# A change to a kernel

A Trainium2 kernel in raw Bass. Each change is traced through the code before it is run; then its result is given, and at the end why.

## The inputs

From the reference program:

~~~python
kernel_name = 'mk_vit_tower_d2_tok_img768_r4_172b73'
~~~

The reference program's inputs, by name, type and shape:

~~~text
x: float32 [128, 3, 64, 64]
L0_tok_ln_gamma: float32 [3840]
L0_tok_ln_beta: float32 [3840]
L0_tok_W: float32 [192, 3840]
L0_tok_b: float32 [192]
L0_attn_w_qkv: float32 [576, 192]
L0_attn_b_qkv: float32 [576]
L0_attn_w_proj: float32 [192, 192]
L0_attn_b_proj: float32 [192]
L0_ffn_gate_w: float32 [192, 4]
L0_ffn_gate_b: float32 [4]
L0_ffn_gate_center: float32 [4]
L0_ffn_w1: float32 [4, 192, 768]
L0_ffn_b1: float32 [4, 768]
L0_ffn_w2: float32 [4, 768, 192]
L0_ffn_b2: float32 [4, 192]
L1_attn_w_key: float32 [512, 192]
L1_attn_w_value: float32 [512, 192]
L1_attn_w_query: float32 [512, 192]
L1_attn_w_gate: float32 [8, 192]
L1_attn_w_out: float32 [192, 512]
L1_ffn_w_fc: float32 [192, 6144]
L1_ffn_w_proj: float32 [6144, 192]
L1_ffn_w_gate: float32 [192, 8]
~~~

## The kernel

This version passes the check below. Parts that the changes do not touch are left out, as marked.

~~~python
from contextlib import ExitStack
import concourse.bass as bass
from concourse import mybir
F32 = mybir.dt.float32
BF16 = mybir.dt.bfloat16
I32 = mybir.dt.int32
I16 = mybir.dt.int16
U32 = mybir.dt.uint32
ALU = mybir.AluOpType
ACT = mybir.ActivationFunctionType
AX = mybir.AxisListType
IMGS, CH, SIDE = 128, 3, 64
# ... lines 13 to 62 left out
def build(nc, x_strips, x_blocks, tok_w, tok_w_un, tok_gb, tok_b, consts, qkv_w, qkv_b, proj_w, proj_b,
          gate0_w, gate0_b, ffn0_a, ffn0_b, ffn0_2, ffn0_b2, lin_q, lin_kT, lin_vT, lin_oT, lin_gT,
          gate1_w, ffn1_a, ffn1_b, ffn1_2, rows0, rows1, made0, made1, out):
    with ExitStack() as ctx:
# ... lines 67 to 69 left out
        def sem(name):
            if name not in sems:
                sems[name] = ctx.enter_context(nc.semaphore(name))
            return sems[name]
# ... lines 74 to 275 left out
        def _(sp):
# ... lines 277 to 306 left out
            for c in range(2):
                sp.dma_start(wnat[0:96, 5 + c, :], proj_w[96 * c:96 * c + 96, :]).then_inc(sem("wnat_in"), 16)
            for c in range(2):
                sp.dma_start(proj_b_col[:, c:c + 1], proj_b[:, 96 * c:96 * c + 96].rearrange("o a -> a o")).then_inc(sem("bias_in"), 16)
            sp.dma_start(b1_rows[:], ffn0_b[K1:K1 + 1, :].rearrange("o (a b) -> (o a) b", b=128)).then_inc(sem("bias_in"), 16)
            sp.dma_start(gate_w0[0][:], gate0_w[0:128, :]).then_inc(sem("gate_in"), 16)
            sp.dma_start(gate_w1[0][0:K1], gate0_w[128:DIM, :]).then_inc(sem("gate_in"), 16)
            sp.dma_start(gate_b[:], gate0_w[DIM:DIM + 1, :].to_broadcast([128, E0])).then_inc(sem("gate_in"), 16)
            sp.dma_start(gate_c[:], gate0_b.to_broadcast([128, E0])).then_inc(sem("gate_in"), 16)
            sp.dma_start(gate_w0[1][:], gate1_w[0:128, :]).then_inc(sem("gate_in"), 16)
            sp.dma_start(gate_w1[1][0:K1], gate1_w[128:DIM, :]).then_inc(sem("gate_in"), 16)
            sp.wait_ge(sem("cst_in"), 32)
            sp.dma_start(made0[TOKS:TOKS + 128 * TILES0, :].rearrange("(k p) c -> p k c", p=128),
                         cst[:, C_ID:C_ID + DIM].unsqueeze(1).to_broadcast([128, TILES0, DIM])).then_inc(sem("made_set"), 16)
            sp.wait_ge(sem("pool_set"), 2)
            sp.dma_start(made1[0:2 * TOKS, :].rearrange("(k p) c -> p k c", p=128),
                         pbc[:, 0, :].unsqueeze(1).to_broadcast([128, 2 * NTOK, DIM])).then_inc(sem("made_set"), 16)
            def rows_out(F):
                for i in range(4):
                    sp.wait_ge(sem("xn_act"), 4 * (1 + F["n"]) + i + 1)
                    sp.dma_start(F["src"].rearrange("(b t) c -> b t c", t=NTOK)[:, 4 * i:4 * i + 4, :],
                                 xn[:, 4 * i:4 * i + 4, :]).then_inc(sem(f"rows_out{F['n']}"), 16)
            def weights_of(F, u, e):
                sp.dma_start(w_up[:, u, 0:HID], F["w1a"][:, bass.ds(e, HID)]).then_inc(sem(f"up_in{u}"), 16)
                for half in range(2):
                    sp.dma_start(w_up[64 * half:64 * half + 64, u, HID:UPW],
                                 F["w1b"][0:K1, bass.ds(e + half * (HID // 2), HID // 2)]).then_inc(sem(f"up_in{u}"), 16)
            def up_weights(F):
                n = F["n"]
                sp.wait_ge(sem(f"tiles_ready{n}"), 1)
                sp.wait_ge(sem(f"x_ps{n}"), 3)
                for k in range(min(F["E"], 6), F["tiles"]):
                    if k >= 6:
                        sp.wait_ge(sem(f"a_ps{n}"), 2 * (k - 5))
                    if n and k == 12:
                        late_set()
                    weights_of(F, k % 6, sp.value_load(te_i[0:1, 0, k:k + 1], min_val=0, max_val=HID * (F["E"] - 1)))
            def late_set():
                sp.wait_ge(sem("shares"), 1)
                sp.dma_start(shares[0:2 * TOKS, :].rearrange("(p k) c -> p (k c)", p=128),
                             pk[:].rearrange("p t s -> p (t s)")).then_inc(sem("shares_out"), 16)
                sp.wait_ge(sem("pool_set"), 6)
                sp.dma_start(late[0:TOKS + 128, :].rearrange("(k p) c -> p k c", p=128),
                             pbc[:, 0, :].unsqueeze(1).to_broadcast([128, NTOK + 1, DIM])).then_inc(sem("made_set"), 16)
            def outputs_in(F):
                n = F["n"]
                for u in range(3):
                    sp.wait_ge(sem(f"y_st{n}{u}"), 16 * ((F["tiles"] - LATE * n + 2 - u) // 3))
                made = F["made"][0:F["sel"] * TOKS, :].rearrange("(b r) c -> b r c", b=IMGS)
                pieces = 8 if n else 4
                per = F["sel"] * NTOK // pieces
                for i in range(pieces):
                    r = slice(per * i, per * (i + 1))
                    sp.dma_start(got[n][:, r, :], made[:, r, :]).then_inc(sem(f"back_{i}"), 16)
            sp.wait_ge(sem("wTr_ready"), 4)
            sp.dma_start(F0["w2"], ffn0_2).then_inc(sem("ffn_in0"), 16)
            sp.dma_start(b2_all, ffn0_b2.to_broadcast([128, E0 * DIM])).then_inc(sem("ffn_in0"), 16)
            sp.wait_ge(sem("o_ps"), 4)
            for k in range(E0):
                weights_of(F0, k, HID * k)
            for c in range(2):
                sp.wait_ge(sem("h_row"), c + 1)
                sp.dma_start(made0[0:TOKS, :].rearrange("(b t) c -> b t c", t=NTOK)[:, 8 * c:8 * c + 8, :],
                             h[:, 8 * c:8 * c + 8, :]).then_inc(sem("made_set"), 16)
            rows_out(F0)
            up_weights(F0)
            for dst, src in ((wqn, lin_q), (wkT0, lin_kT[0:128]), (wkT1[0:K1], lin_kT[128:DIM]), (wvT0, lin_vT[0:128]),
                             (wvT1[0:K1], lin_vT[128:DIM]), (woT, lin_oT), (wgT0, lin_gT[0:128]), (wgT1[0:K1], lin_gT[128:DIM])):
                sp.dma_start(dst, src).then_inc(sem("lin_in"), 16)
            outputs_in(F0)
            for k in range(6):
                sp.wait_ge(sem("a_ps0"), 2 * (TILES0 - (TILES0 - 1 - k) % 6))
                weights_of(F1, k, HID * k)
            for e in range(0, E1, 2):
                a, b = e * HCH * DIM, (e + 2) * HCH * DIM
                sp.dma_start(F1["w2"][:, a:b], ffn1_2[:, a:b]).then_inc(sem("ffn_in1"), 16)
            rows_out(F1)
            up_weights(F1)
            outputs_in(F1)
            for u in range(3):
                sp.wait_ge(sem(f"y_st1{u}"), 16 * ((TILES1 + 2 - u) // 3))
            for i in range(4):
                r = slice(4 * i, 4 * i + 4)
                sp.dma_start(got_late[:, r, :], late[0:TOKS, :].rearrange("(b t) c -> b t c", t=NTOK)[:, r, :]).then_inc(sem(f"back_{i}"), 16)
            for i, (a, b) in enumerate(STORES):
                sp.wait_ge(sem("h_final"), i + 1)
                sp.dma_start(out[:, a:b, :], h[:, a:b, :]).then_inc(sem("out_done"), 16)
            sp.wait_ge(sem("out_done"), 16 * len(STORES))
        @block.gpsimd
        def _(pool):
            steps = [0]
            def link(ins):
                steps[0] += 1
                ins.then_inc(sem("pool_step"), 1)
                pool.wait_ge(sem("pool_step"), steps[0])
            pool.memset(xT1[K1:128, :], 1.0).then_inc(sem("pool_set"), 1)
            pool.wait_ge(sem("pool_set"), 1)
            link(pool.memset(wnat[96:128, 5:7, :], 0.0))
            link(pool.memset(pbc[:, 0, :], 0.0))
            for w in gate_w1:
                pool.memset(w[K1:128], 0.0).then_inc(sem("pool_set"), 1)
            pool.memset(wnat[64:128, 4, :], 0.0).then_inc(sem("pool_set"), 1)
            pool.wait_ge(sem("pool_set"), 4)
            pool.wait_ge(sem("w_row"), 1)
            for n, (P, b) in enumerate(TRIPLES + [(None, 0), (None, 1)]):
                half = slice(3 * (n % 2), 3 * (n % 2) + 3)
                if n < 8:
                    k = w_chunk(P, b)
                    if n < 2:
                        link(pool.tensor_copy(sum_g[:, half], wg[:, k:k + 3, :]))
                    else:
                        link(pool.tensor_tensor(sum_g[:, half], sum_g[:, half], wg[:, k:k + 3, :], ALU.add))
                if n >= 2:
                    pool.wait_ge(sem("beta_scaled"), n + 1)
                    pool.tensor_tensor(sum_b[:, half], sum_b[:, half], prod[:, half], ALU.add).then_inc(sem("beta_added"), 1)
            pool.wait_ge(sem("beta_added"), 8)
            for s in (sum_g, sum_b):
                link(pool.tensor_tensor(s[:, 0:3, :], s[:, 0:3, :], s[:, 3:6, :], ALU.add))
                link(pool.tensor_tensor(s[:, 0, :], s[:, 0, :], s[:, 1, :], ALU.add))
                pool.tensor_tensor(s[:, 0, :], s[:, 0, :], s[:, 2, :], ALU.add).then_inc(sem("w_sums"), 1)
            pool.wait_ge(sem("o_ps"), 4)
            pool.memset(aqT1[K1:K1 + 3], 1.0).then_inc(sem("pool_set"), 1)
            def exchange(F):
                n, N = F["n"], F["tiles"]
                def load(k):
                    pool.indirect_dma_start(sx[:, k % 6], None, F["src"],
                                            bass.IndirectOffsetOnAxis(from_i[:, k:k + 1], 0)).then_inc(sem(f"sx_in{k % 6}"), 16)
                pool.wait_ge(sem(f"rows_out{n}"), 64)
                pool.wait_ge(sem("places"), 2 * n + 1)
                for k in range(10):
                    if k >= 6:
                        pool.wait_ge(sem(f"x_ps{n}"), k - 5)
                    load(k)
                pool.wait_ge(sem("places"), 2 * n + 2)
                pool.wait_ge(sem("made_set"), 64)
                for k in range(N - LATE * n):
                    pool.wait_ge(sem(f"y_out{n}"), k + 1)
                    pool.indirect_dma_start(F["made"], bass.IndirectOffsetOnAxis(to_i[:, k:k + 1], 0), yo[:, k % 3],
                                            None, compute_op=(ALU.add, ALU.bypass)[n]).then_inc(sem(f"y_st{n}{k % 3}"), 16)
                    if k + 10 < N:
                        pool.wait_ge(sem(f"x_ps{n}"), k + 5)
                        load(k + 10)
                    if n and k == 14:
                        pool.wait_ge(sem("shares_out"), 16)
                        for x in range(LATE):
                            pool.indirect_dma_start(share[:, x:x + 1], None, shares,
                                                    bass.IndirectOffsetOnAxis(to_i[:, N - LATE + x:N - LATE + x + 1], 0)
                                                    ).then_inc(sem("share_in"), 16)
            exchange(F0)
            pool.memset(pbc[:, 0, :], 0.0).then_inc(sem("pool_set"), 1)
            exchange(F1)
            pool.wait_ge(sem("made_set"), 80)
            for k in range(TILES1 - LATE, TILES1):
                pool.wait_ge(sem("y_out1"), k + 1)
                if k > TILES1 - LATE:
                    pool.wait_ge(sem(f"y_st1{(k - 1) % 3}"), 16 * ((k - 1) // 3 + 1))
                pool.indirect_dma_start(late, bass.IndirectOffsetOnAxis(late_i[:, k - TILES1 + LATE:k - TILES1 + LATE + 1], 0), yo[:, k % 3],
                                        None, compute_op=ALU.add).then_inc(sem(f"y_st1{k % 3}"), 16)
        @block.scalar
        def _(act):
            steps = [0]
            def link(ins):
                steps[0] += 1
                ins.then_inc(sem("act_step"), 1)
                act.wait_ge(sem("act_step"), steps[0])
            act.wait_ge(sem("gb_in"), 16)
# ... lines 473 to 1087 left out
        def _(dve):
# ... lines 1089 to 1521 left out
                                       by_expert(F), ALU.mult))
                link(dve.tensor_reduce(tot[:, 0:per], inc.rearrange("p (e s) -> p s e", e=E), AX.X, ALU.add))
                slot, tile, spot = (tot[:, x * per:x * per + per] for x in range(3))
                link(dve.tensor_scalar(tile, slot, 1 / 128, -0.49609375, ALU.mult, ALU.add))
                link(dve.tensor_scalar(tile, tile, ROUND, ROUND, ALU.add, ALU.subtract))
                link(dve.scalar_tensor_tensor(spot, tile, -128.0, slot, ALU.mult, ALU.add))
                hot = in_tile(F)
                wide = [128, per, N]
                dve.tensor_tensor(hot[:, :, 0, :], cst[:, C_TILE:C_TILE + N].unsqueeze(1).to_broadcast(wide),
                                  tile.unsqueeze(2).to_broadcast(wide), ALU.is_equal).then_inc(sem("hot"), 1)
                for c in range(per):
                    ins = dve.tensor_scalar(place[:, c, :], iota_bf[:], spot[:, c:c + 1], float(c + 1), ALU.is_equal, ALU.mult)
                    if c % 4 == 3:
                        ins.then_inc(sem("placed"), 1)
                tk = rt[0:1, 1280:1280 + (E - 1) * N].rearrange("p (e k) -> p e k", e=E - 1)
                link(dve.tensor_tensor(tk, cst[0:1, C_TILE:C_TILE + N].unsqueeze(1).to_broadcast([1, E - 1, N]),
                                       first[0:1, 1:E].unsqueeze(2).to_broadcast([1, E - 1, N]), ALU.is_gt))
                col, row, g = (rt[:, 256 + 40 * x:256 + 40 * x + N] for x in range(3))
                dve.wait_ge(sem("inverse_ps"), n + 1)
                link(dve.tensor_scalar(g, ps[:, 7, 0:N], 1.0, None, ALU.max))
                dve.tensor_scalar(col, ps[:, 7, 0:N], -1.0 - 0.5 * n, None, ALU.add)
                link(dve.reciprocal(g, g))
                link(dve.tensor_tensor(row, ps[:, 7, N:2 * N], g, ALU.mult))
                link(dve.scalar_tensor_tensor(row, row, float(per), col, ALU.mult, ALU.add))
                dve.tensor_scalar(from_i[:, 0:N], row, 1.0 / sel, 0.0, ALU.mult, ALU.max).then_inc(sem("places"), 1)
                link(dve.tensor_reduce(rt[0:1, 1600:1600 + N], tk.rearrange("p e k -> p k e"), AX.X, ALU.add))
                link(dve.tensor_tensor(rt[0:1, 1600:1600 + N], rt[0:1, 1600:1600 + N], own, ALU.add))
                dve.tensor_scalar(te_i[0:1, 0, 0:N], rt[0:1, 1600:1600 + N], float(HID), None, ALU.mult)
                if n == 0:
                    dve.tensor_scalar(te_i[0:1, 2, 0:N], rt[0:1, 1600:1600 + N], float(DIM), None, ALU.mult)
                    dve.tensor_scalar(te_i[0:1, 3, 0:N], rt[0:1, 1600:1600 + N], float(HCH), None, ALU.mult)
                dve.tensor_scalar(te_i[0:1, 1, 0:N], rt[0:1, 1600:1600 + N], float(HCH * DIM), None,
                                  ALU.mult).then_inc(sem(f"tiles_ready{n}"), 1)
                dump, none = rt[:, 1280:1280 + N], g
                pad = rt[:, 1324:1324 + LATE]
                link(dve.tensor_scalar(dump, cst[:, C_TILE:C_TILE + N], 128.0, cst[:, C_P + 1 + n:C_P + 2 + n], ALU.mult, ALU.add))
                link(dve.scalar_tensor_tensor(none, row, -0.75, dump, ALU.is_lt, ALU.mult))
                if n:
                    tail = slice(N - LATE, N)
                    link(dve.tensor_scalar(pad, row[:, tail], -0.75, cst[:, C_P + 1:C_P + 2], ALU.is_lt, ALU.mult))
                    dve.tensor_tensor(late_i[:], from_i[:, tail], pad, ALU.add)
                dve.scalar_tensor_tensor(to_i[:, 0:N], row, 0.5 * n, none, ALU.add, ALU.add).then_inc(sem("places"), 1)
                if n:
                    dve.wait_ge(sem("exp_out"), 2)
                    link(dve.tensor_scalar(c16, d16, 1.0, None, ALU.add))
                    link(dve.reciprocal(pk[:, :, 0], c16))
                    dve.tensor_tensor(pk[:, :, 1], d16, pk[:, :, 0], ALU.mult).then_inc(sem("shares"), 1)
            def weighted(start, end):
                for i in range(start, end):
                    dve.wait_ge(sem(f"back_{i}"), 32 if i < 4 else 16)
                    for s in range(2):
                        for t in range(2 * i, 2 * i + 2):
                            ins = dve.scalar_tensor_tensor(h[:, t, :], got[1][:, 2 * t + s, :], pk[:, t, s:s + 1], h[:, t, :], ALU.mult, ALU.add)
                        if s == 0:
                            link(ins)
                    ins.then_inc(sem("h_sum"), 1)
            def copies(F):
                n, N = F["n"], F["tiles"]
                def turned(k, u):
                    dve.wait_ge(sem(f"x_ps{n}"), k + 1)
                    at_least(dve, sem(f"a_ps{n}"), 2 * k - 10)
                    dve.tensor_copy(sT[:, u, 0:128], ps[:, 0, 0:128])
                    dve.tensor_copy(sT[0:64, u, 128:256], ps[0:64, 0, 128:256])
                    dve.tensor_copy(sT[64:128, u, 128:256], ps[0:64, 0, 128:256]).then_inc(sem(f"x_out{n}"), 1)
                def result(k, u, j):
                    if n == 0:
                        e = dve.value_load(te_i[0:1, 2, bass.ds(k, 1)], min_val=0, max_val=(E0 - 1) * DIM)
                    dve.wait_ge(sem(f"b_ps{n}"), k + 1)
                    at_least(dve, sem(f"y_st{n}{u % 3}"), 32 * j + 16 * (u // 3))
                    if n == 0:
                        ins = dve.tensor_tensor(yo[:, u % 3], ps[:, result_bank(k, N), 0:DIM], b2_all[:, bass.ds(e, DIM)], ALU.add)
                    elif isinstance(k, int) and k >= N - LATE:
                        x = k - N + LATE
                        ins = dve.tensor_scalar(yo[:, u % 3], ps[:, result_bank(k, N), 0:DIM], share[:, x:x + 1], None, ALU.mult)
                    else:
                        ins = dve.tensor_copy(yo[:, u % 3], ps[:, result_bank(k, N), 0:DIM])
                    ins.then_inc(sem(f"y_out{n}"), 1)
                def step(k, u, j):
                    for b in range(3):
                        if not isinstance(k, int) or k + 3 + b < N:
# ... lines 1602 to 1608 stand in the diff
                dve.wait_ge(sem(f"tiles_ready{n}"), 1)
                dve.wait_ge(sem(f"rows_out{n}"), 64)
                for k in range(3):
                    turned(k, k)
                triples_of(dve, N, step)
                if N % 3:
                    result(N - 1, (N - 1) % 6, (N - 1) // 6)
            layer_norms(ins)
            dve.wait_ge(sem("near_xn"), 5)
            route(F0)
            copies(F0)
            dve.wait_ge(sem("lin_in"), 128)
            dve.memset(k0bd, 0.0)
            dve.memset(v0bd, 0.0)
            dve.tensor_copy(wgx0, wgT0.unsqueeze(2).to_broadcast([128, 8, 16]))
            for w in (wkT1, wvT1, wgx1, first1):
                dve.memset(w[K1:128], 0.0)
            dve.tensor_copy(wgx1[0:K1], wgT1[0:K1].unsqueeze(2).to_broadcast([K1, 8, 16]))
            mean = ltmp[:, 16:20]
            link(dve.tensor_reduce(mean, wqn, AX.X, ALU.add))
            link(dve.tensor_scalar(mean, mean, -1 / DIM, None, ALU.mult))
            dve.tensor_tensor(wqn, wqn, mean.unsqueeze(2).to_broadcast([128, 4, DIM]), ALU.add).then_inc(sem("lin_set"), 1)
            for i in range(4):
                dve.wait_ge(sem(f"back_{i}"), 16)
                ins = ln_stats(4 * i, 4 * i + 4)
            layer_norms(ins)
            def plus_normed(start, end):
                for t in range(start, end):
                    ins = dve.tensor_scalar(h[:, t, :], h[:, t, :], stat[:, 448 + t:449 + t], stat[:, 480 + t:481 + t], ALU.mult, ALU.add)
                ins.then_inc(sem("h_plus"), 1)
            dve.wait_ge(sem("xT0_ready"), 12)
            dve.wait_ge(sem("xT1_ready"), 12)
            dve.wait_ge(sem("first_ps"), 1)
            fy, fm = ps[:, 6, 384:400], ps[:, 6, 400:416]
            dve.tensor_tensor(first0, xT0[:, 0::128], fy, ALU.mult)
            for n in range(2):
                r = slice(64 * n, 64 * n + 64)
                def odd(x):
                    return x.rearrange("p (m n j) -> p m n j", m=2, n=2)[:, :, n, :]
                ins = dve.tensor_tensor(odd(first1[0:K1]), odd(xT1[r, 0::128]), odd(fy[r]), ALU.mult)
            link(ins)
            dve.tensor_tensor(first0, first0, fm, ALU.add)
            dve.tensor_tensor(first1[0:K1], first1[0:K1], fm[0:K1], ALU.add).then_inc(sem("first_x"), 1)
            dve.wait_ge(sem("near_xn"), 6)
            plus_normed(8, 12)
            dve.wait_ge(sem("lin_set"), 1)
            for n, bd in enumerate((k0bd, v0bd)):
                dve.wait_ge(sem("lin_kv"), n + 1)
                for half in range(2):
                    r = slice(64 * half, 64 * half + 64)
                    ins = dve.tensor_copy(bd[r, :, 16 * half:16 * half + 16], ps[r, 4 + n, :].rearrange("p (c s) -> p c s", c=4)[:, :, 0:16])
                ins.then_inc(sem("lin_bd"), 1)
            dve.wait_ge(sem("lin_kv"), 3)
            link(dve.tensor_tensor(ltmp[:, 0:16], ps[:, 6, 0:16], cst[:, C_SEL:C_SEL + 16], ALU.mult))
            dve.tensor_reduce(stat[:, 500:501], ltmp[:, 0:16], AX.X, ALU.add).then_inc(sem("exp_in"), 1)
            plus_normed(12, 16)
            dve.wait_ge(sem("exp_out"), 1)
            link(dve.tensor_scalar(stat[:, 502:503], stat[:, 501:502], 1.0, None, ALU.add))
            link(dve.reciprocal(stat[:, 503:504], stat[:, 502:503]))
            dve.wait_ge(sem("lin_ab"), 2)
            link(dve.tensor_scalar(Bo, ps[:, 7, 0:DIM], stat[:, 503:504], None, ALU.mult))
            for tb in range(4):
                dve.wait_ge(sem("lin_s"), tb + 1)
                dec = cst[:, C_DEC + 4 * tb:C_DEC + 4 * tb + 4].unsqueeze(2).to_broadcast([128, 4, 128])
                dve.tensor_tensor(PT[:, 512 * tb:512 * tb + 512].rearrange("p (t b) -> p t b", t=4),
                                  ps[:, 2 + tb, :].rearrange("p (t b) -> p t b", t=4), dec, ALU.mult).then_inc(sem("lin_p"), 1)
            dve.wait_ge(sem("h_plus"), 3)
            for b in range(8):
                dve.wait_ge(sem("lin_o"), b + 1)
                for t in range(2 * b, 2 * b + 2):
                    ins = dve.scalar_tensor_tensor(h[:, t, :], lin_ps(t), stat[:, 464 + t:465 + t], h[:, t, :], ALU.mult, ALU.add)
                ins.then_inc(sem("h_row"), 1)
                if b:
                    dve.wait_ge(sem("h_row"), 2 + b)
                    ln_stats(2 * b - 2, 2 * b)
            dve.wait_ge(sem("h_row"), 10)
            layer_norms(ln_stats(14, 16))
# ... lines 1686 to 1692 stand in the diff
                r = slice(4 * i, 4 * i + 4)
                dve.tensor_tensor(h[:, r, :], h[:, r, :], got_late[:, r, :], ALU.add).then_inc(sem("h_final"), 1)
def constants():
    import numpy as np
    c = np.zeros((128, C_END), np.float32)
    p = np.arange(128)
    c[:, C_ID:C_ID + 128] = np.eye(128)
    c[:, C_TRI:C_TRI + 128] = p[:, None] < p[None, :]
    c[:, C_ONE:C_ONE + 128] = 1
    c[:, C_PA] = p // 16 % 2 == 0
    c[:, C_PB] = p // 16 % 2 == 1
    c[:, C_KE] = (p // 16 % 2 == 0) * HD ** -0.5
    c[:, C_KO] = (p // 16 % 2 == 1) * HD ** -0.5
    s, t = p[:, None] % NTOK, np.arange(NTOK)[None, :]
    c[:, C_DEC:C_DEC + NTOK] = np.where(s < t, 0.1 * 0.95 ** np.maximum(t - 1 - s, 0), 0)
    c[:, C_SEL:C_SEL + NTOK] = s == t
    c[:, C_IOTA:C_IOTA + 8] = np.arange(8)
    c[:, C_TILE:C_TILE + 40] = np.arange(40)
    c[:, C_P] = p
    c[:, C_P + 1] = TOKS + 1 + p
    c[:, C_P + 2] = 2 * TOKS + 1 + p
    c[:, C_IOTA128:C_IOTA128 + 128] = p[None, :]
    seg = np.ones((E0 * 16 + E1 * 32,))
    seg[0:E0 * 16:16] = 0
    seg[E0 * 16::32] = 0
    c[:, C_SEG:] = seg
    return c
def lay_out(inputs):
    import numpy as np
    a = {k: np.asarray(v) for k, v in inputs.items()}
    x = a["x"].reshape(IMGS, CH, NB, BLK, NB, BLK)
    rolled = np.roll(x, 1, axis=2).reshape(IMGS, CH, 4, 2, BLK, NB, BLK)
    d = {"x_strips": rolled.transpose(3, 4, 6, 2, 5, 1, 0).reshape(128, 4, NB, CH * IMGS),
         "x_blocks": x.transpose(0, 2, 4, 1, 3, 5).reshape(IMGS, NB * NB, BFEAT)}
    def tok(w):
        n = w.shape[0]
        w = w.reshape(n, 2, BLK, 2, BLK, 5, CH)
        sh = np.empty((128, 2, 4, CH, n), w.dtype)
        un = np.empty((128, 2, CH, n), w.dtype)
        for P in range(2):
            for b in range(-1, 3):
                g = {(0, 0): 1, (1, 1): 2, (0, 1): 3, (1, 0): 4}[P, int(b >= 1)]
                sh[:, P, b + 1] = w[:, :, :, (b + 1) % 2, :, g, :].transpose(1, 2, 3, 4, 0).reshape(128, CH, n)
        for b in range(2):
            un[:, b] = w[:, ::-1, :, b, :, 0, :].transpose(1, 2, 3, 4, 0).reshape(128, CH, n)
        return sh.reshape(128, NCHUNK, n), un.reshape(128, 6, n)
    d["tok_w"], d["tok_w_un"] = tok(a["L0_tok_W"])
    gs, gu = tok(a["L0_tok_ln_gamma"][None])
    bs, bu = tok(a["L0_tok_ln_beta"][None])
    d["tok_gb"] = np.concatenate([gs[..., 0], gu[..., 0], bs[..., 0], bu[..., 0]], 1)
    d["tok_b"] = a["L0_tok_b"][None]
    d["consts"] = constants()
    d["qkv_w"], d["qkv_b"] = a["L0_attn_w_qkv"], a["L0_attn_b_qkv"][None]
    d["proj_w"], d["proj_b"] = a["L0_attn_w_proj"], a["L0_attn_b_proj"][None]
    def chunked(w):
        return w.reshape(-1, 128, w.shape[-1]).transpose(1, 0, 2)
    d["gate0_w"] = np.concatenate([a["L0_ffn_gate_w"], a["L0_ffn_gate_b"][None]])
    d["gate0_b"] = a["L0_ffn_gate_center"][None]
    up = a["L0_ffn_w1"].transpose(1, 0, 2).reshape(DIM, E0 * HID)
    d["ffn0_a"], d["ffn0_b"] = up[:128], np.concatenate([up[128:], a["L0_ffn_b1"].reshape(1, -1)])
    d["ffn0_2"] = a["L0_ffn_w2"].reshape(E0, HCH, 128, DIM).transpose(2, 0, 1, 3).reshape(128, -1)
    d["ffn0_b2"] = a["L0_ffn_b2"].reshape(1, -1)
    d["lin_q"] = chunked(a["L1_attn_w_query"])
    d["lin_kT"], d["lin_vT"] = a["L1_attn_w_key"].T, a["L1_attn_w_value"].T
    d["lin_oT"] = chunked(a["L1_attn_w_out"].T)
    d["lin_gT"] = a["L1_attn_w_gate"].T
    d["gate1_w"] = a["L1_ffn_w_gate"]
    up = a["L1_ffn_w_fc"].reshape(DIM, HID, E1).transpose(0, 2, 1).reshape(DIM, E1 * HID)
    d["ffn1_a"], d["ffn1_b"] = up[:128], up[128:]
    d["ffn1_2"] = a["L1_ffn_w_proj"].reshape(HCH, 128, DIM, E1).transpose(1, 3, 0, 2).reshape(128, -1)
    return {k: np.ascontiguousarray(v) for k, v in d.items()}
def kernel(**inputs):
    import concourse.bacc as _bacc
    from concourse.bass_utils import run_bass_kernel_spmd as _run
    nc = _bacc.Bacc("TRN2", target_bir_lowering=False, num_devices=1)
    arrays = lay_out(inputs)
    args = {n: nc.dram_tensor(n, a.shape, F32, kind="ExternalInput").ap() for n, a in arrays.items()}
    args["out"] = nc.dram_tensor("out", (IMGS, NTOK, DIM), F32, kind="ExternalOutput").ap()
    for n, tiles in enumerate((TILES0, TILES1)):
        args[f"rows{n}"] = nc.dram_tensor(f"rows{n}", (TOKS, DIM), F32).ap()
# ... lines 1773 to 1776 left out
~~~

## The check

Each version is built for the chip and then run in the instruction-level simulator with its race detector on. The run must end, and the outputs must be finite and agree with the reference within bounds. A version can fail by a data race, a semaphore race, a deadlock, NaN or inf, wrong values, a read of memory that it has not written, or a refusal by the build. The simulator fills memory that was never written with NaN and refuses most reads of bytes that still belong to an earlier tile.

## Change 1, to the kernel above

~~~diff
--- before.py
+++ after.py
@@ -1602,7 +1602,7 @@
                             turned(k + 3 + b, (u + 3 + b) % 6)
                         if n and isinstance(k, int) and k + 3 == N:
                             dve.wait_ge(sem("share_in"), 16 * LATE)
-                            weighted(*((0, 0), (0, 2), (2, 5))[b])
+                            weighted(0, (0, 0, 1)[b])
                         result(k + b, u + b, j)
                 if n == 0:
                     dve.wait_ge(sem("ffn_in0"), 32)
@@ -1686,7 +1686,7 @@
             dve.wait_ge(sem("near_xn"), 7)
             route(F1)
             copies(F1)
-            weighted(5, 8)
+            weighted(1, 8)
             dve.wait_ge(sem("h_sum"), 8)
             for i in range(4):
                 dve.wait_ge(sem(f"back_{i}"), 48)
~~~

### Trace

1. The diff, in order.
 - Hunk 1, in `step`, for `n` true and `k + 3 == N`: `weighted` ranges (0,0), (0,2), (2,5) for b = 0, 1, 2 become (0,0), (0,0), (0,1). Touched: waits on `back_0`..`back_4`, reads of `got[1]` and `pk`, updates of `h`, increments of `h_sum`.
 - Hunk 2, after `copies(F1)`: `weighted(5, 8)` becomes `weighted(1, 8)`. Same buffers, `i` = 1..7.

2. Coverage of rows. Before: 0,1 then 2,3,4 then 5,6,7. After: 0, then 1 to 7. Each `i` updates `t` = 2i and 2i+1. `i`=0 takes t=0,1 and `got[1]` rows 0..3; `i`=4 takes t=8,9 and rows 16..19; `i`=7 takes t=14,15 and rows 28..31. `h_sum` still gets one increment per `i`, 8 in all, so `dve.wait_ge(sem("h_sum"), 8)` is reachable. The empty call `weighted(0, 0)` never reaches its `ins` line. The arithmetic is unchanged.

3. Can it deadlock? At b = 2 the vector queue waits, of the `back_i`, only for `back_0` >= 32, then issues `result(N-1, ...)`. Fewer waits now stand before that result. The calls moved later need the loads of `outputs_in(F1)`, which wait for scatters of the first `TILES1 - LATE` tiles. The final scatters on pool need `y_out1` at N, which comes before `weighted(1, 8)`. No cycle appears.

4. Who increments `back_i`?
 - `outputs_in(F0)`: `pieces = 4`, so `back_0`..`back_3` get 16 each.
 - `outputs_in(F1)`: `pieces = 8`, so `back_0`..`back_7` get 16 each. Totals: 32 for i < 4, 16 for i = 4..7.
 - The `got_late` loop: `back_0`..`back_3` get 16 more, total 48.
 The first 16 are consumed by `dve.wait_ge(sem(f"back_{i}"), 16)` before the linear attention layer, so F0's part is complete. The wait for 32 is meant to say that the F1 piece landed.

5. What kept the third increment away from the wait for 32 before the change? The SP queue issues the late loads after `sp.wait_ge(sem(f"y_st1{u}"), 16 * ((TILES1 + 2 - u) // 3))` for all three u. That total includes the scatter of tile N-1, which pool issues after `y_out1` >= N. The vector queue produces that `y_out1` in `result(N-1, ...)`, and `weighted(0,2)` and `weighted(2,5)` stood before it. Hence waits on `back_0`..`back_3` had passed before any late load could be issued.

6. The same chain after the change. For `back_0` the wait is in `weighted(0, 1)` at b = 2, still before `result(N-1)`. It stays closed. For `back_1`, `back_2`, `back_3` the waits come after `copies(F1)`, hence after the last `y_out1`. Pool can scatter tile N-1, `y_st1` can reach its totals and SP can issue the late loads while the vector queue is still at `back_0` or `back_1`.

7. Does SP hold the late load until the F1 load of the same semaphore has finished? Between `outputs_in(F1)` and the late loop the only waits are on `y_st1`; none is on `back_i`. Take i = 1: the semaphore stands at 16, the F1 piece brings up to 16 in single engine completions, and the late load brings another 16. With 12 from F1 and 4 from the late load, the value is 32 while some of `got[1]` rows 4..7 has not landed. The Trainium skill's DMA page gives this hazard for two DMAs in flight sharing one semaphore, and says completion is not FIFO per issuing engine. Sharing the SP queue therefore orders nothing here.

8. Could another wait on the vector queue prove the F1 loads done? `weighted` holds only the `back_i` wait and a `link` on the queue's own step. The end of `copies(F1)` gives scatter and result counts, not load completion. `back_4`..`back_7` have one contributor, so 16 is unambiguous. The final wait for 48 needs all increments and is sound.

9. `got_late` is declared in left-out lines, so whether it shares bytes with `got[1]` stays undecided. The finding does not need it.

10. Weighing: coverage, counts and progress hold. The unordered late increment on `back_1`..`back_3` against the wait for 32 follows from the printed order. A premature read of `got[1]` is its consequence. The forecast is a semaphore race, reported on those waits.

Verdict before the run: it fails with a semaphore race (chance of passing: 8 in 100).

### Result

The version failed with a semaphore race.

~~~text
SemaphoreRace: SP (I-1137) increments semaphore 141:back_1 from 32 to 48 and is not ordered after DVE (I-8894)'s wait for it >= 32, which can be met by SP (I-1126) (incremented it to 32) and also by this update: on hardware the wait may pass after either.
~~~

## Trying a fix

Steps 6 and 7 found it: I-1137 is the late load raising `back_1` from 32 to 48, unordered against wait I-8894 for 32, which I-1126, the F1 load, should meet. SP needs proof of the moved sums; `h_sum` at 5 restores the old order, whatever bytes `got_late` occupies.

~~~diff
--- before.py
+++ after.py
@@ -386,4 +386,5 @@
             for u in range(3):
                 sp.wait_ge(sem(f"y_st1{u}"), 16 * ((TILES1 + 2 - u) // 3))
+            sp.wait_ge(sem("h_sum"), 5)
             for i in range(4):
                 r = slice(4 * i, 4 * i + 4)
~~~

The fifth `h_sum` increment follows the vector waits on `back_0` to `back_4`, so every late increment comes after the waits for 32. Those sums need only the loads of `outputs_in(F1)`, already issued by SP, so no cycle forms. The sums stay after the last result, as the change intends. No semaphore or buffer is added. The remaining risk is a left-out user of `h_sum` or a hidden dependence on the moved sums. Chance of passing: 91 in 100.

The patched version passed the check.

The pass confirms that ordering the late loads behind the first five sums removes the reported race, with no deadlock in the simulator; the patched version was not run on a chip. It cures the fault on `back_1` to `back_3` but over-orders: a count of 4 would serve these semaphores. The fifth sum is a precaution about `got_late`, whose declaration is left out. The patch makes the late loads wait for sums 1 to 4; sum 0 came before them already, since it stands before `result(N-1, ...)`.

## Why change 1 failed

The rule is that a DMA increment which a wait did not count must be ordered after that wait, or after the increments that it counted. Before the change, the sums for `i` = 1 to 4 stood before the result whose scatter the late loads need, and that protected the waits. The Trainium skill's DMA page states the same hazard for two DMAs in flight on one semaphore. A chip could therefore read `got[1]` rows 4 to 7 before they land.

The trace in hindsight. The forecast was right. Steps 5 to 7 decided it. Step 6's finding that `back_0` stays closed holds. One clause of step 6 is false: the late loads cannot be issued while the vector queue is "still at `back_0`", since that wait stands before `result(N-1, ...)` and so before the last `y_out1`. Only the waits on `back_1` to `back_3` are exposed, so the forecast is unaffected. The result settles the race on `back_1`; the same race on `back_2` and `back_3` follows from the code but is not named. Step 9 left the placement of `got_late` open because its declaration is not printed. Neither run settles it, since the patched version keeps the late loads behind the first five sums.

To carry over. When a wait on a semaphore with several DMA increments is moved later, check whether the next increment's issue was held back only by work that used to follow that wait.
